# A change to a kernel

A Trainium2 kernel in Tile. Each change is traced through the code before it is run; then its result is given, and at the end why.

## The inputs

From the reference program:

~~~python
kernel_name = 'mk_seq_postln_d1_jaxref_r8_7bf0c0'
~~~

The reference program's inputs, by name, type and shape:

~~~text
L0_attn_x: float32 [4, 1024, 128]
L0_attn_Wq: float32 [128, 128]
L0_attn_bq: float32 [128]
L0_attn_Wk: float32 [128, 128]
L0_attn_bk: float32 [128]
L0_attn_Wv: float32 [128, 128]
L0_attn_bv: float32 [128]
L0_attn_Wa: float32 [16, 128]
L0_attn_ba: float32 [16]
L0_attn_Wb: float32 [16, 128]
L0_attn_bb: float32 [16]
L0_attn_conv_q: float32 [128, 1, 4]
L0_attn_conv_k: float32 [128, 1, 4]
L0_attn_conv_v: float32 [128, 1, 4]
L0_attn_Wo: float32 [128, 128]
L0_attn_bo: float32 [128]
L0_ffn_in_proj_w: float32 [384, 128]
L0_ffn_in_proj_b: float32 [384]
L0_ffn_out_w: float32 [128, 128]
L0_ffn_out_b: float32 [128]
L0_ffn_gate_w: float32 [8, 128]
L0_ffn_gate_b: float32 [8]
L0_ffn_w1: float32 [8, 512, 128]
L0_ffn_b1: float32 [8, 512]
L0_ffn_w2: float32 [8, 128, 512]
L0_ffn_b2: float32 [8, 128]
L0_ffn_ln1_g: float32 [128]
L0_ffn_ln1_b: float32 [128]
L0_ffn_ln2_g: float32 [128]
L0_ffn_ln2_b: float32 [128]
~~~

## The kernel

This version passes the check below. Lines that stand in the diff are not repeated here, as marked.

~~~python
from contextlib import ExitStack
import concourse.bass as bass
import concourse.tile as tile
from concourse import mybir
from concourse._compat import with_exitstack
from concourse.masks import make_identity
F32 = mybir.dt.float32
AF = mybir.ActivationFunctionType
ALU = mybir.AluOpType
AX = mybir.AxisListType
ADD, SUB, MUL = ALU.add, ALU.subtract, ALU.mult
P = 128
B, N, C = 4, 1024, 128
H, DH = 16, 8
HD = DH // 2
# ... lines 16 to 29 stand in the diff
    const = ctx.enter_context(tc.tile_pool(name="const", bufs=1))
    pa = ctx.enter_context(tc.tile_pool(name="pa", bufs=1))
    pr = ctx.enter_context(tc.tile_pool(name="pr", bufs=1))
    pl = ctx.enter_context(tc.tile_pool(name="pl", bufs=1))
    psum = ctx.enter_context(
        tc.tile_pool(name="psum", bufs=2, space=bass.MemoryType.PSUM)
    )
    dram = ctx.enter_context(
# ... lines 38 to 44 stand in the diff
    make_identity(nc, ident)
    wqkv = ct([P, 3, C], "wqkv")
    nc.sync.dma_start(wqkv, d["wqkvT"])
    bqkv = ct([P, 3], "bqkv")
    nc.sync.dma_start(bqkv, d["bqkv"])
    cw = ct([P, 3, KC], "cw")
    nc.sync.dma_start(cw, d["cw"])
    wab0 = ct([P, 2, H], "wab0")
    nc.sync.dma_start(wab0, d["wabT"])
    bab = ct([P, 2], "bab")
    nc.sync.dma_start(bab, d["bab"])
    diag = ct([P, 3, KC, P], "diag")
    for i in range(3):
        for j in range(KC):
            nc.vector.tensor_scalar(
                diag[:, i, j, :], ident, cw[:, i, j : j + 1], None, MUL
            )
    wab = ct([P, 2, H, 2], "wab")
    for f in range(2):
        nc.vector.tensor_copy(wab[:, :, :, f], wab0)
    ones = ct([P, P], "ones")
    nc.vector.memset(ones, 1.0)
    eps_ln = ct([P, 4], "eps_ln")
# ... lines 68 to 80 stand in the diff
    rows = {}
    for name in ("bo", "out_b", "ln1_g", "ln1_b", "ln2_g", "ln2_b"):
# ... lines 83 to 96 stand in the diff
        for name, t in rows.items():
# ... lines 98 to 123 stand in the diff
        xT = pa.tile([P, B, T], F32, tag="xT", name=f"xT{c}")
        nc.scalar.copy(xT, ps)
        z = pa.tile([P, 3, B, T + 3], F32, tag="z", name=f"z{c}", bufs=2)
        zs[c] = z
        for i in range(3):
            ps = psum.tile([P, B, T], F32, tag="pa", name=f"ps_z{c}_{i}")
            nc.tensor.matmul(ps, lhsT=wqkv[:, i, :], rhs=xT, start=True, stop=True)
            nc.scalar.activation(
                z[:, i, :, 2 : T + 2], ps, AF.Silu, bias=bqkv[:, i : i + 1]
            )
        zf = z.rearrange("p i b t -> p (i b) t")
        if c == 0:
            nc.gpsimd.memset(zf[:, :, 0:2], 0.0)
        else:
            before_z = zs[c - 1].rearrange("p i b t -> p (i b) t")
            nc.gpsimd.tensor_copy(zf[:, :, 0:2], before_z[:, :, T : T + 2])
            nc.gpsimd.tensor_copy(before_z[:, :, T + 2 : T + 3], zf[:, :, 2:3])
        if c == NCHUNK - 1:
            nc.gpsimd.memset(zf[:, :, T + 2 : T + 3], 0.0)
        ps = psum.tile([P, 2, T], F32, tag="pa", name=f"ps_g{c}")
        for b in range(B):
            for i in range(2):
                nc.tensor.matmul(
                    ps[32 * b : 32 * b + 32, i, :],
                    lhsT=wab[:, i, :, :],
                    rhs=xT[:, b, :],
# ... lines 150 to 166 stand in the diff
                nc.tensor.matmul(
                    ps,
                    lhsT=diag[:, i, j, :],
                    rhs=z[:, i, :, j : j + T],
# ... lines 171 to 181 stand in the diff
                    nc.tensor.matmul(
                        ps[32 * b : 32 * b + 32, :],
                        lhsT=ones[:, 0:32],
                        rhs=sq[:, b, :],
                        start=True,
# ... lines 187 to 357 stand in the diff
        return pl.tile(shape, F32, tag=name.rstrip("0123456789"), name=name, bufs=bufs)
    def layernorm(r, y):
        st = small([P, B, 6], "ln_st", 2)
        mv = small([P, B, 2], "ln_mv", 2)
        for s in range(B):
            nc.vector.bn_stats(st[:, s, :], r[:, s, :])
            nc.vector.bn_aggr(mv[:, s, :], st[:, s, :])
        rs = small([P, B], "ln_rs", 2)
        nc.gpsimd.tensor_tensor(rs, mv[:, :, 1], eps_ln, ADD)
        nc.gpsimd.tensor_tensor(rs, rs, neg_half, ALU.pow)
        nm = small([P, B], "ln_nm", 2)
        nc.vector.scalar_tensor_tensor(nm, mv[:, :, 0], -1.0, rs, MUL, MUL)
        for s in range(B):
            nc.scalar.activation(
                y[:, s, :],
                r[:, s, :],
                AF.Identity,
                bias=nm[:, s : s + 1],
                scale=rs[:, s : s + 1],
            )
# ... lines 378 to 407 stand in the diff
        transposed(x1, x1T, c, "x1T")
# ... lines 409 to 420 stand in the diff
                qkv[:, None, :, C : 2 * C].to_broadcast([P, 2, B, C]),
                MUL,
            )
            nc.vector.tensor_reduce(
                sc[:, s : s + 2],
                prod.rearrange("p s t (h e) -> p s t h e", e=DH),
                AX.X,
                ADD,
            )
        mx = small([P, B, H], f"mx{c}")
        nc.vector.tensor_reduce(
            mx, sc.rearrange("p s t h -> p s h t"), AX.X, ALU.max
        )
        nc.vector.tensor_tensor(
            sc, sc, mx[:, :, None, :].to_broadcast([P, B, B, H]), SUB
        )
        nc.scalar.activation(sc, sc, AF.Exp, scale=float(DH) ** -0.5)
        den = small([P, B, H], f"den{c}")
        nc.vector.tensor_reduce(den, sc.rearrange("p s t h -> p s h t"), AX.X, ADD)
        nc.vector.reciprocal(den, den)
        nc.vector.tensor_tensor(
            sc, sc, den[:, :, None, :].to_broadcast([P, B, B, H]), MUL
# ... lines 443 to 449 stand in the diff
                    sc[:, s + i, :, :, None].to_broadcast([P, B, H, DH]),
                    qkv[:, :, 2 * C : 3 * C].rearrange("p t (h e) -> p t h e", e=DH),
                    MUL,
                )
            gp.tensor_tensor(prod[:, :, 0:2], prod[:, :, 0:2], prod[:, :, 2:4], ADD)
            gp.tensor_tensor(cx[:, s : s + 2], prod[:, :, 0], prod[:, :, 1], ADD)
        cxT = tile2k(f"cxT{c}")
        transposed(cx, cxT, c, "cxT")
        x1b = tile2k(f"x1b{c}")
        gp.tensor_tensor(x1b, x1, row(rows["out_b"]), ADD)
        ps = psum.tile([P, B, C], F32, tag="pc", name=f"ps_ao{c}")
        for s in range(B):
            nc.tensor.matmul(
                ps[:, s, :], lhsT=cxT[:, s, :], rhs=out_w, start=True, stop=True
            )
        r2 = tile2k(f"r2_{c}")
        nc.vector.tensor_tensor(r2, ps, x1b, ADD)
        x2 = tile2k(f"x2_{c}", "x2", 2)
        layernorm(r2, x2)
        gp.tensor_tensor(x2, x2, row(rows["ln1_g"]), MUL)
# ... lines 470 to 476 stand in the diff
            )
        pb = small([P, B, E], f"pb{c}")
        nc.vector.tensor_tensor(
            pb, ps, gate_b[:, None, :].to_broadcast([P, B, E]), ADD
        )
        g4 = small([P, B], f"gm{c}")
        nc.vector.tensor_reduce(g4, pb, AX.X, ALU.max)
        nc.vector.tensor_tensor(pb, pb, g4[:, :, None].to_broadcast([P, B, E]), SUB)
        nc.scalar.activation(pb, pb, AF.Exp)
        g5 = small([P, B], f"gs{c}")
        nc.vector.tensor_reduce(g5, pb, AX.X, ADD)
        nc.vector.reciprocal(g5, g5)
        nc.vector.tensor_tensor(pb, pb, g5[:, :, None].to_broadcast([P, B, E]), MUL)
        gt_ = small([P, B, E, E], f"gt{c}")
        eq = small([P, B, E, E], f"eq{c}")
        other = pb[:, :, None, :].to_broadcast([P, B, E, E])
        own = pb[:, :, :, None].to_broadcast([P, B, E, E])
        nc.vector.tensor_tensor(gt_, other, own, ALU.is_gt)
        nc.vector.tensor_tensor(eq, other, own, ALU.is_equal)
        nc.vector.tensor_tensor(
            eq, eq, before[:, None, :, :].to_broadcast([P, B, E, E]), MUL
        )
        nc.vector.tensor_tensor(gt_, gt_, eq, ADD)
        cb = small([P, B, E], f"cb{c}", 2)
        nc.vector.tensor_reduce(cb, gt_, AX.X, ADD)
        nc.vector.tensor_scalar(cb, cb, 1.5, None, ALU.is_lt)
        nc.vector.tensor_tensor(cb, cb, pb, MUL)
        g6 = small([P, B], f"gd{c}")
        nc.vector.tensor_reduce(g6, cb, AX.X, ADD)
        nc.vector.reciprocal(g6, g6)
        nc.vector.tensor_tensor(cb, cb, g6[:, :, None].to_broadcast([P, B, E]), MUL)
        routed[c] = (x1, x2, x2T, cb)
# ... lines 509 to 522 stand in the diff
            )
# ... lines 524 to 540 stand in the diff
                    AF.Relu,
                    bias=b1[:, e, f : f + 1],
                )
                hs.append(h)
            ps = psum.tile([P, B, C], F32, tag="pc", name=f"ps_m{c}_{e}")
            for s in range(B):
                for f in range(NF):
# ... lines 548 to 554 stand in the diff
            m = tile2k(f"m{c}_{e}", "m", 2)
            nc.vector.tensor_tensor(
                m, ps, cb[:, :, e : e + 1].to_broadcast([P, B, C]), MUL
            )
            gp.tensor_tensor(acc, acc, m, ADD)
        y = tile2k(f"y{c}")
        layernorm(acc, y)
        gp.tensor_tensor(y, y, row(rows["ln2_g"]), MUL)
        gp.tensor_tensor(y, y, row(rows["ln2_b"]), ADD)
        gp.tensor_tensor(y, y, x1, ADD)
        res = tile2k(f"res{c}")
        layernorm(y, res)
        nc.sync.dma_start(
            out[:, c * T : (c + 1) * T, :].rearrange("b t c -> t b c"), res
        )
    project(0)
    project(1)
    prepare(0)
    load_layer_weights()
    for c in range(NCHUNK):
        if c + 2 < NCHUNK:
            project(c + 2)
        if c + 1 < NCHUNK:
            prepare(c + 1)
        if c > 0:
            attend(c - 1)
# ... lines 581 to 586 stand in the diff
def _arrays(i):
    import numpy as np
    i = {n.removeprefix("L0_"): np.asarray(v) for n, v in i.items()}
    def at(n):
        return i["attn_" + n]
    def ff(n):
        return i["ffn_" + n]
    def heads(v):
        return np.tile(np.repeat(v, 2), B)
    a = {
        "x": at("x"),
        "wqkvT": np.stack([at(n).T for n in ("Wq", "Wk", "Wv")], 1),
        "bqkv": np.stack([at(n) for n in ("bq", "bk", "bv")], 1),
# ... lines 600 to 608 stand in the diff
        "b1T": ff("b1").reshape(E, NF, P).transpose(2, 0, 1),
        "w2T": ff("w2").transpose(2, 0, 1).reshape(NF, P, E, C).transpose(1, 2, 0, 3),
        "b2": ff("b2"),
        "bo": at("bo"),
    }
    for n in ("out_b", "gate_b", "ln1_g", "ln1_b", "ln2_g", "ln2_b"):
        a[n] = ff(n)
    return {n: np.ascontiguousarray(v) for n, v in a.items()}
def kernel(**inputs):
    import concourse.bacc as bacc
    from concourse.bass_utils import run_bass_kernel_spmd
    nc = bacc.Bacc("TRN2", target_bir_lowering=False, num_devices=1)
    arrays, aps = {}, {}
    for n, v in _arrays(inputs).items():
        arrays[f"in_{n}"] = v
        aps[n] = nc.dram_tensor(
            f"in_{n}", v.shape, mybir.dt.from_np(v.dtype), kind="ExternalInput"
        ).ap()
    out = nc.dram_tensor("out", (B, N, C), F32, kind="ExternalOutput").ap()
    with tile.TileContext(nc) as tc:
        delta_moe_kernel(tc, aps, out)
    r = run_bass_kernel_spmd(nc, [arrays], core_ids=[0])
    return r.results[0]["out"]
~~~

## The check

Each version is built for the chip and then run in the instruction-level simulator with its race detector on. The run must end, and the outputs must be finite and agree with the reference within bounds. A version can fail by a data race, a semaphore race, a deadlock, NaN or inf, wrong values, a read of memory that it has not written, or a refusal by the build. The simulator fills memory that was never written with NaN and refuses most reads of bytes that still belong to an earlier tile. Tile gives a tile its slot at its first write; tiles of one tag take their slots in the order in which the code first writes them, while other ready work may be reordered; a deadlock over slots is found when the kernel is built.

## Change 1, to the kernel above

~~~diff
--- before.py
+++ after.py
@@ -16,14 +16,19 @@
 KC = 4
 T = 128
 NCHUNK = N // T
-J = 4
+J = 8
 NB = T // J
+BN = B * NB
 PAIRS = J * (J - 1) // 2
+ROWS = PAIRS + J
 SUBB = 4
+HALF = NB // 2
 E, F = 8, 512
 NF = F // P
 def pair(j, i):
     return j * (j - 1) // 2 + i
+def row_of(j):
+    return j * (j + 1) // 2
 @with_exitstack
 def delta_moe_kernel(ctx: ExitStack, tc: tile.TileContext, d: dict, out: bass.AP):
     nc = tc.nc
@@ -38,7 +43,7 @@
         tc.tile_pool(name="bounce", bufs=2, space=bass.MemoryType.DRAM)
     )
     def work(name):
-        return pr.tile([P, DH * T], F32, tag="work", name=name, bufs=4)
+        return pr.tile([P, 1536], F32, tag="work", name=name, bufs=3)
     def ct(shape, name):
         return const.tile(shape, F32, tag=name, name=name)
     ident = ct([P, P], "ident")
@@ -68,13 +73,11 @@
     nc.vector.memset(eps_ln, 1e-5)
     neg_half = ct([P, 4], "neg_half")
     nc.vector.memset(neg_half, -0.5)
-    w1 = ct([P, E, F], "w1")
-    w2 = ct([P, E, NF, C], "w2")
     b1 = ct([P, E, NF], "b1")
     b2 = ct([E, C], "b2")
-    wo = ct([P, DH, 2, C], "wo")
+    wo = ct([P, C], "wo")
     in_w = ct([P, 3 * C], "in_w")
-    in_b = ct([1, 3 * C], "in_b")
+    in_b = ct([P, 3 * C], "in_b")
     out_w = ct([P, C], "out_w")
     gate_w = ct([P, E], "gate_w")
     gate_b = ct([P, E], "gate_b")
@@ -83,14 +86,9 @@
         rows[name] = ct([P, C], name)
     before = ct([P, E, E], "before")
     def load_layer_weights():
-        nc.gpsimd.memset(wo, 0.0)
-        for b in range(B):
-            for f in range(2):
-                nc.sync.dma_start(
-                    wo[32 * b + f : 32 * b + 32 : 2, :, b % 2, :], d["woT"]
-                )
+        nc.sync.dma_start(wo, d["woT"])
         nc.sync.dma_start(in_w, d["in_wT"])
-        nc.sync.dma_start(in_b, d["in_b"])
+        nc.sync.dma_start(in_b, d["in_b"].partition_broadcast(P))
         nc.sync.dma_start(out_w, d["out_wT"])
         nc.sync.dma_start(gate_w, d["gate_wT"])
         nc.sync.dma_start(gate_b, d["gate_b"].partition_broadcast(P))
@@ -98,26 +96,64 @@
             nc.sync.dma_start(t, d[name].partition_broadcast(P))
         nc.sync.dma_start(b1, d["b1T"])
         nc.sync.dma_start(b2, d["b2"])
-        for e in range(E):
-            nc.sync.dma_start(w1[:, e, :], d["w1T"][:, e, :])
-            nc.sync.dma_start(w2[:, e, :, :], d["w2T"][:, e, :, :])
         nc.gpsimd.memset(before, 0.0)
         for e in range(1, E):
             nc.gpsimd.memset(before[:, e, 0:e], 1.0)
-    tinv = []
+    head_sum = ct([P, H, 2], "head_sum")
+    nc.gpsimd.memset(head_sum, 1.0)
+    nc.gpsimd.affine_select(
+        out=head_sum,
+        in_=head_sum,
+        compare_op=ALU.is_ge,
+        fill=0.0,
+        base=0,
+        pattern=[[-DH, H], [0, 2]],
+        channel_multiplier=1,
+    )
+    nc.gpsimd.affine_select(
+        out=head_sum,
+        in_=head_sum,
+        compare_op=ALU.is_ge,
+        fill=0.0,
+        base=DH - 1,
+        pattern=[[DH, H], [0, 2]],
+        channel_multiplier=-1,
+    )
+    spread = ct([P, H, DH], "spread")
+    nc.gpsimd.memset(spread, 0.0)
+    for b in range(B):
+        nc.gpsimd.affine_select(
+            out=spread[32 * b : 32 * b + 32],
+            in_=spread[32 * b : 32 * b + 32],
+            compare_op=ALU.not_equal,
+            fill=1.0,
+            base=0,
+            pattern=[[-2, H], [0, DH]],
+            channel_multiplier=1,
+        )
+    def spread_heads(ps, t):
+        for b in range(B):
+            nc.tensor.matmul(
+                ps[:, b, :],
+                lhsT=spread[32 * b : 32 * b + 32],
+                rhs=t[32 * b : 32 * b + 32],
+                start=True,
+                stop=True,
+                tile_position=(32 * b, 0),
+            )
+    decay = []
     for n in range(2):
-        t = ct([P, NB, J, J], f"tinv{n}")
+        t = ct([P, NB, J, J + 1], f"decay{n}")
         nc.gpsimd.memset(t, 0.0)
         for j in range(J):
-            nc.gpsimd.memset(t[:, :, j, j], 1.0)
-        tinv.append(t)
-    xts, zs, gates = {}, {}, {}
+            nc.gpsimd.memset(t[:, :, j, j + 1], 1.0)
+        decay.append(t)
+    zs, gates = {}, {}
     def project(c):
-        xt = pa.tile([P, B, C], F32, tag="xt", name=f"xt{c}", bufs=4)
+        xt = pa.tile([P, B, C], F32, tag="xt", name=f"xt{c}", bufs=2)
         nc.sync.dma_start(
             xt, d["x"][:, c * T : (c + 1) * T, :].rearrange("b t c -> t b c")
         )
-        xts[c] = xt
         ps = psum.tile([P, B, T], F32, tag="pa", name=f"ps_xT{c}")
         for b in range(B):
             nc.tensor.transpose(ps[:, b, :], xt[:, b, :], ident)
@@ -150,17 +186,23 @@
                     start=True,
                     stop=True,
                 )
-        g = pr.tile([P, 2, T], F32, tag="gates", name=f"gates{c}", bufs=3)
+        g = pr.tile([P, 2, T], F32, tag="gates", name=f"gates{c}", bufs=2)
         for i in range(2):
             nc.scalar.activation(
                 g[:, i, :], ps[:, i, :], AF.Sigmoid, bias=bab[:, i : i + 1]
             )
         gates[c] = g
     pre = {}
+    def over(t, m):
+        return t[:, None, :].to_broadcast([P, m, t.shape[-1]])
     def prepare(c):
+        gp = nc.gpsimd
         z = zs.pop(c)
-        bounce = dram.tile([3, B, P, T], F32, tag="bounce", name=f"bounce{c}")
-        rn = pr.tile([P, 2, T], F32, tag="rn", name=f"rn{c}")
+        bounce = dram.tile([5, B, P, T], F32, tag="bounce", name=f"bounce{c}", bufs=3)
+        def leave(i, t):
+            nc.sync.dma_start(bounce[i].rearrange("b c t -> c b t"), t)
+        rn = pr.tile([P, 2, T], F32, tag="rn", name=f"rn{c}", bufs=2)
+        ys = []
         for i in range(3):
             ps = psum.tile([P, B, T], F32, tag="pa", name=f"ps_c{c}_{i}")
             for j in range(KC):
@@ -171,11 +213,11 @@
                     start=(j == 0),
                     stop=(j == KC - 1),
                 )
-            y = pa.tile([P, B, T], F32, tag="conv", name=f"conv{c}_{i}", bufs=2)
+            y = pa.tile([P, B, T], F32, tag="conv", name=f"conv{c}_{i}", bufs=4)
+            ys.append(y)
             nc.scalar.activation(y, ps, AF.Silu)
-            nc.sync.dma_start(bounce[i].rearrange("b c t -> c b t"), y)
             if i < 2:
-                sq = pa.tile([P, B, T], F32, tag="conv", name=f"sq{c}_{i}", bufs=2)
+                sq = pa.tile([P, B, T], F32, tag="conv", name=f"sq{c}_{i}", bufs=4)
                 nc.scalar.activation(sq, y, AF.Square)
                 ps = psum.tile([P, T], F32, tag="pa", name=f"ps_n{c}_{i}")
                 for b in range(B):
@@ -187,171 +229,248 @@
                         stop=True,
                     )
                 nc.scalar.activation(rn[:, i, :], ps, AF.Sqrt)
-        q = pr.tile([P, HD, T], F32, tag="q", name=f"q{c}", bufs=2)
-        k = pr.tile([P, DH, T], F32, tag="k", name=f"k{c}", bufs=2)
-        v = pr.tile([P, HD, T], F32, tag="v", name=f"v{c}", bufs=2)
+        leave(0, ys[0])
+        nc.vector.tensor_scalar(rn, rn, 1e-6, None, ADD)
+        nc.vector.reciprocal(rn, rn)
+        a, bb = gates[c][:, 0, :], gates.pop(c)[:, 1, :]
+        av = a.rearrange("p (n j) -> p n j", j=J)
+        dt = decay[c % 2]
+        gp.tensor_copy(dt[:, :, 0, 0], av[:, :, 0])
+        for j in range(1, J):
+            gp.tensor_tensor(
+                dt[:, :, j, 0 : j + 1],
+                dt[:, :, j - 1, 0 : j + 1],
+                av[:, :, j : j + 1].to_broadcast([P, NB, j + 1]),
+                MUL,
+            )
+        nb = pr.tile([P, NB, J], F32, tag="nb", name=f"nb{c}")
+        gp.tensor_scalar(nb, bb.rearrange("p (n j) -> p n j", j=J), -1.0, None, MUL)
+        nbg = pr.tile([P, NB, J], F32, tag="nbg", name=f"nbg{c}")
+        gp.tensor_tensor(nbg, nb, dt[:, :, :, 0], MUL)
+        last = pr.tile([P, NB, J], F32, tag="last", name=f"last{c}")
+        gp.tensor_copy(last, dt[:, :, J - 1, 1 : J + 1])
+        coef = pr.tile([P, NB, PAIRS], F32, tag="coef", name=f"coef{c}")
+        for j in range(1, J):
+            gp.tensor_tensor(
+                coef[:, :, pair(j, 0) : pair(j, j)],
+                dt[:, :, j, 1 : j + 1],
+                nb[:, :, j : j + 1].to_broadcast([P, NB, j]),
+                MUL,
+            )
+        def spread_by(out, t, y, name):
+            ps = psum.tile([P, B, T], F32, tag="pa", name=f"ps_{name}{c}")
+            spread_heads(ps, t)
+            nc.vector.tensor_tensor(out, ps, y, MUL)
+        def flat(t):
+            return t.rearrange("p n j -> p (n j)")
+        k = pa.tile([P, B, T], F32, tag="k", name=f"k{c}")
+        spread_by(k, rn[:, 1, :], ys[1], "rk")
+        leave(1, k)
+        x = pa.tile([P, 2, B, T], F32, tag="x", name=f"x{c}")
+        spread_by(x[:, 0], flat(nbg), k, "nbg")
+        spread_by(x[:, 1], bb, ys[2], "b")
+        kd = pa.tile([P, B, T], F32, tag="kd", name=f"kd{c}")
+        spread_by(kd, flat(last), k, "last")
+        leave(2, kd)
+        kv = k.rearrange("p b (n j) -> p (b n) j", j=J)
+        ps = psum.tile([P, NB * PAIRS], F32, tag="pa", name=f"ps_kk{c}")
+        for g in range(2):
+            kk = work(f"kk{c}_{g}")[:, 0 : BN // 2 * PAIRS]
+            kk = kk.rearrange("p (n q) -> p n q", q=PAIRS)
+            cut = slice(g * BN // 2, (g + 1) * BN // 2)
+            for j in range(1, J):
+                gp.tensor_tensor(
+                    kk[:, :, pair(j, 0) : pair(j, j)],
+                    kv[:, cut, 0:j],
+                    kv[:, cut, j : j + 1].to_broadcast([P, BN // 2, j]),
+                    MUL,
+                )
+            for m in range(2):
+                b = 2 * g + m
+                nc.tensor.matmul(
+                    ps[32 * b : 32 * b + 32, :],
+                    lhsT=head_sum,
+                    rhs=kk[:, m * NB : (m + 1) * NB, :],
+                    start=True,
+                    stop=True,
+                    tile_position=(0, 32 * b),
+                )
+        nl = coef.rearrange("p n q -> p (n q)")
+        nc.vector.tensor_tensor(nl, ps, nl, MUL)
+        nlc = pa.tile([P, B, NB * PAIRS], F32, tag="nlc", name=f"nlc{c}")
+        for b in range(B):
+            ps = psum.tile([P, NB * PAIRS], F32, tag="pa", name=f"ps_nl{c}_{b}")
+            nc.tensor.matmul(
+                ps,
+                lhsT=spread[32 * b : 32 * b + 32],
+                rhs=nl[32 * b : 32 * b + 32],
+                start=True,
+                stop=True,
+                tile_position=(32 * b, 0),
+            )
+            nc.scalar.copy(nlc[:, b, :], ps)
+        nlv = nlc.rearrange("p b (n q) -> p (b n) q", q=PAIRS)
+        xv = x.rearrange("p x b (n j) -> p x (b n) j", j=J)
+        for j in range(1, J):
+            t = work(f"row{c}_{j}")[:, 0 : 2 * BN * (j + 1)]
+            t = t.rearrange("p (x n i) -> p x n i", x=2, i=j + 1)
+            nc.scalar.copy(t[:, :, :, j], xv[:, :, :, j])
+            gp.tensor_tensor(
+                t[:, :, :, 0:j],
+                xv[:, :, :, 0:j],
+                nlv[:, None, :, pair(j, 0) : pair(j, j)].to_broadcast([P, 2, BN, j]),
+                MUL,
+            )
+            nc.vector.tensor_reduce(xv[:, :, :, j], t, AX.X, ADD)
+        leave(3, x[:, 0])
+        leave(4, x[:, 1])
+        def rows_of(i, n):
+            return bounce[i].rearrange("b (h e) t -> (b h) e t", e=n)
+        ks = pr.tile([P, DH, T], F32, tag="kd_r", name=f"kd_r{c}", bufs=2)
+        for f in range(2):
+            nc.sync.dma_start(ks[f::2], rows_of(2, DH))
+        w = work(f"w{c}")[:, 0 : DH * T].rearrange("p (e t) -> p e t", e=DH)
+        for f in range(2):
+            nc.sync.dma_start(w[f::2], rows_of(3, DH))
+        u0 = pr.tile([P, HD, T], F32, tag="u0", name=f"u0_{c}", bufs=2)
+        nc.sync.dma_start(u0, rows_of(4, HD))
+        wt = pr.tile([P, T, DH], F32, tag="wt", name=f"wt{c}", bufs=2)
+        nc.scalar.copy(wt.rearrange("p t e -> p e t"), w)
+        pre[c] = (dt, rn, bounce, ks, u0, wt)
+    def ring(name):
+        return psum.tile([P, HALF, HD * DH + HD * J], F32, tag="su", name=name)
+    current = [None]
+    found = {}
+    def recur(c):
+        dt, rn, bounce, ks, u0, wt = pre.pop(c)
+        if c == 0:
+            current[0] = ring("su_first")
+            nc.vector.memset(current[0][:, 0, 0 : HD * DH], 0.0)
+        st = pr.tile([P, NB, DH, HD], F32, tag="st", name=f"st{c}")
+        ut = pr.tile([P, T, HD], F32, tag="ut", name=f"ut{c}")
+        for n in range(NB):
+            if n % SUBB == 0:
+                z1 = pr.tile(
+                    [P, SUBB, HD, J, DH + 1], F32, tag="z1", name=f"z1_{c}_{n}", bufs=2
+                )
+                for m in range(SUBB):
+                    nc.scalar.copy(
+                        z1[:, m, :, :, DH], u0[:, :, (n + m) * J : (n + m + 1) * J]
+                    )
+            su = current[0]
+            here = su[:, n % HALF, :]
+            s = here[:, 0 : HD * DH].rearrange("p (d e) -> p d e", e=DH)
+            u = here[:, HD * DH :].rearrange("p (d j) -> p d j", j=J)
+            cut = slice(n * J, (n + 1) * J)
+            z1n = z1[:, n % SUBB]
+            nc.vector.tensor_tensor(
+                z1n[:, :, :, 0:DH],
+                s[:, :, None, :].to_broadcast([P, HD, J, DH]),
+                wt[:, None, cut, :].to_broadcast([P, HD, J, DH]),
+                MUL,
+            )
+            nc.vector.tensor_reduce(u, z1n, AX.X, ADD)
+            final = c == NCHUNK - 1 and n == NB - 1
+            if not final:
+                p3 = pr.tile(
+                    [P, HD, DH, J + 1], F32, tag="p3", name=f"p3_{c}_{n}", bufs=2
+                )
+                nc.vector.tensor_scalar(
+                    p3[:, :, :, J], s, dt[:, n, J - 1, 0:1], None, MUL
+                )
+                nc.vector.tensor_tensor(
+                    p3[:, :, :, 0:J],
+                    u[:, :, None, :].to_broadcast([P, HD, DH, J]),
+                    ks[:, None, :, cut].to_broadcast([P, HD, DH, J]),
+                    MUL,
+                )
+                if n % HALF == HALF - 1:
+                    current[0] = ring(f"su{c}_{n}")
+                nc.vector.tensor_reduce(
+                    current[0][:, (n + 1) % HALF, 0 : HD * DH].rearrange(
+                        "p (d e) -> p d e", e=DH
+                    ),
+                    p3,
+                    AX.X,
+                    ADD,
+                )
+            if n % HALF == HALF - 1:
+                m = n + 1 - HALF
+                nc.scalar.copy(
+                    st[:, m : m + HALF].rearrange("p n e d -> p n d e"),
+                    su[:, :, 0 : HD * DH].rearrange("p n (d e) -> p n d e", e=DH),
+                )
+                nc.scalar.copy(
+                    ut[:, m * J : (m + HALF) * J, :].rearrange(
+                        "p (n j) d -> p n d j", j=J
+                    ),
+                    su[:, :, HD * DH :].rearrange("p n (d j) -> p n d j", j=J),
+                )
+        found[c] = (dt, rn, bounce, st, ut)
+    outs = {}
+    def output(c):
+        gp = nc.gpsimd
+        dt, rn, bounce, st, ut = found.pop(c)
+        q = pr.tile([P, HD, T], F32, tag="q", name=f"q{c}")
         nc.sync.dma_start(q, bounce[0].rearrange("b (h e) t -> (b h) e t", e=HD))
+        k = pr.tile([P, DH, T], F32, tag="k_r", name=f"k_r{c}")
         for f in range(2):
             nc.sync.dma_start(
                 k[f::2], bounce[1].rearrange("b (h e) t -> (b h) e t", e=DH)
             )
-        nc.sync.dma_start(v, bounce[2].rearrange("b (h e) t -> (b h) e t", e=HD))
-        nc.vector.tensor_scalar(rn, rn, 1e-6, None, ADD)
-        nc.vector.reciprocal(rn, rn)
-        def over(t, m):
-            return t[:, None, :].to_broadcast([P, m, T])
-        gp = nc.gpsimd
-        gp.tensor_tensor(k, k, over(rn[:, 1, :], DH), MUL)
-        gp.tensor_tensor(q, q, over(rn[:, 0, :], HD), MUL)
-        a, bb = gates[c][:, 0, :], gates[c][:, 1, :]
-        def by_step(t):
-            return t.rearrange("p (n j) -> p j n", j=J)
-        av = by_step(a)
-        dp = pr.tile([P, PAIRS, NB], F32, tag="dp", name=f"dp{c}")
-        gt = pr.tile([P, T], F32, tag="gt", name=f"gt{c}", bufs=2)
-        gv = by_step(gt)
-        gp.tensor_copy(gv[:, 0, :], av[:, 0, :])
-        for j in range(1, J):
-            if j > 1:
-                gp.tensor_tensor(
-                    dp[:, pair(j, 0) : pair(j, j - 1), :],
-                    dp[:, pair(j - 1, 0) : pair(j - 1, j - 1), :],
-                    av[:, j : j + 1, :].to_broadcast([P, j - 1, NB]),
-                    MUL,
-                )
-            gp.tensor_copy(dp[:, pair(j, j - 1), :], av[:, j, :])
-            gp.tensor_tensor(gv[:, j, :], gv[:, j - 1, :], av[:, j, :], MUL)
-        nb = pr.tile([P, T], F32, tag="nb", name=f"nb{c}")
-        gp.tensor_scalar(nb, bb, -1.0, None, MUL)
-        nbv = by_step(nb)
-        nbg = pr.tile([P, T], F32, tag="nbg", name=f"nbg{c}")
-        gp.tensor_tensor(nbg, nb, gt, MUL)
-        dl = pr.tile([P, T], F32, tag="dl", name=f"dl{c}")
-        dlv = by_step(dl)
-        gp.tensor_copy(dlv[:, 0 : J - 1, :], dp[:, pair(J - 1, 0) : PAIRS, :])
-        gp.memset(dlv[:, J - 1, :], 1.0)
-        kg = pr.tile([P, DH, T], F32, tag="kg", name=f"kg{c}", bufs=2)
-        gp.tensor_tensor(kg, k, over(nbg, DH), MUL)
-        kd = pr.tile([P, DH, T], F32, tag="kd", name=f"kd{c}", bufs=2)
-        gp.tensor_tensor(kd, k, over(dl, DH), MUL)
-        kv = k.rearrange("p e (n j) -> p j n e", j=J)
-        nl = pr.tile([P, PAIRS, NB], F32, tag="nl", name=f"nl{c}")
-        for j in range(1, J):
-            kk = work(f"kk{c}_{j}")[:, 0 : (J - 1) * NB * DH]
-            kk = kk.rearrange("p (j n e) -> p j n e", j=J - 1, e=DH)
+        qt = pr.tile([P, T, HD], F32, tag="qt", name=f"qt{c}")
+        gp.tensor_tensor(
+            qt.rearrange("p t d -> p d t"), q, over(rn[:, 0, :], HD), MUL
+        )
+        qg = pr.tile([P, NB, J, HD], F32, tag="qg", name=f"qg{c}")
+        qtv = qt.rearrange("p (n j) d -> p n j d", j=J)
+        gp.tensor_tensor(
+            qg, qtv, dt[:, :, :, 0:1].to_broadcast([P, NB, J, HD]), MUL
+        )
+        utv = ut.rearrange("p (n j) d -> p n j d", j=J)
+        qu = pr.tile([P, NB, ROWS], F32, tag="qu", name=f"qu{c}")
+        for j in range(J):
+            t = work(f"qu{c}_{j}")[:, 0 : NB * (j + 1) * HD]
+            t = t.rearrange("p (n i d) -> p n i d", n=NB, d=HD)
             gp.tensor_tensor(
-                kk[:, 0:j],
-                kv[:, 0:j],
-                kv[:, j : j + 1].to_broadcast([P, j, NB, DH]),
+                t,
+                utv[:, :, 0 : j + 1, :],
+                qtv[:, :, j : j + 1, :].to_broadcast([P, NB, j + 1, HD]),
                 MUL,
             )
-            nc.vector.tensor_reduce(
-                nl[:, pair(j, 0) : pair(j, j), :], kk[:, 0:j], AX.X, ADD
-            )
-        gp.tensor_tensor(nl, nl, dp, MUL)
-        for j in range(1, J):
-            row = nl[:, pair(j, 0) : pair(j, j), :]
+            mine = qu[:, :, row_of(j) : row_of(j + 1)]
+            nc.vector.tensor_reduce(mine, t, AX.X, ADD)
+            gp.tensor_tensor(mine, mine, dt[:, :, j, 1 : j + 2], MUL)
+        o = pr.tile([P, DH, T], F32, tag="o", name=f"o{c}")
+        ov = o.rearrange("p e (n j) -> p n e j", j=J)
+        kv = k.rearrange("p e (n j) -> p n e j", j=J)
+        for j in range(J):
+            w = HD + j + 1
+            t = work(f"o{c}_{j}")[:, 0 : NB * DH * w]
+            t = t.rearrange("p (n e w) -> p n e w", n=NB, w=w)
             gp.tensor_tensor(
-                row, row, nbv[:, j : j + 1, :].to_broadcast([P, j, NB]), MUL
-            )
-        ti = tinv[c % 2]
-        tv = ti.rearrange("p n j i -> p j i n")
-        for j in range(1, J):
-            gp.tensor_copy(tv[:, j, 0:j, :], nl[:, pair(j, 0) : pair(j, j), :])
-            for m in range(1, j):
-                tmp = pr.tile([P, J, NB], F32, tag="subst", name=f"subst{c}_{j}_{m}")
-                gp.tensor_tensor(
-                    tmp[:, 0:m, :],
-                    tv[:, m, 0:m, :],
-                    nl[:, pair(j, m), None, :].to_broadcast([P, m, NB]),
-                    MUL,
-                )
-                gp.tensor_tensor(
-                    tv[:, j, 0:m, :], tv[:, j, 0:m, :], tmp[:, 0:m, :], ADD
-                )
-        pre[c] = (q, k, v, a, bb, gt, kg, kd, ti)
-    state = [None]
-    outs = {}
-    def recur(c):
-        q, k, v, a, bb, gt, kg, kd, ti = pre.pop(c)
-        if c == 0:
-            s = pr.tile([P, HD, DH], F32, tag="s_first", name="s_first", bufs=2)
-            nc.vector.memset(s, 0.0)
-            state[0] = s
-        start = state[0]
-        u = pr.tile([P, HD, T], F32, tag="u", name=f"u{c}", bufs=2)
-        for n in range(NB):
-            if n % SUBB == 0:
-                p1 = pr.tile(
-                    [P, SUBB, HD, J, DH + 1], F32, tag="p1", name=f"p1_{c}_{n}", bufs=2
-                )
-                cut = slice(n * J, (n + SUBB) * J)
-                nc.vector.tensor_tensor(
-                    p1[:, :, :, :, DH],
-                    v[:, :, cut].rearrange("p d (n j) -> p n d j", j=J),
-                    bb[:, cut]
-                    .rearrange("p (n j) -> p n j", j=J)[:, :, None, :]
-                    .to_broadcast([P, SUBB, HD, J]),
-                    MUL,
-                )
-            s = state[0]
-            cut = slice(n * J, (n + 1) * J)
-            p1n = p1[:, n % SUBB]
-            nc.vector.tensor_tensor(
-                p1n[:, :, :, 0:DH],
-                s[:, :, None, :].to_broadcast([P, HD, J, DH]),
-                kg[:, :, cut]
-                .rearrange("p e j -> p j e")[:, None, :, :]
-                .to_broadcast([P, HD, J, DH]),
+                t[:, :, :, 0:HD],
+                st,
+                qg[:, :, j : j + 1, :].to_broadcast([P, NB, DH, HD]),
                 MUL,
             )
-            w = pr.tile([P, HD, J], F32, tag="w", name=f"w{c}_{n}", bufs=3)
-            nc.vector.tensor_reduce(w, p1n, AX.X, ADD)
-            p3 = pr.tile([P, HD, DH, J + 1], F32, tag="p3", name=f"p3_{c}_{n}", bufs=3)
-            nc.vector.tensor_scalar(
-                p3[:, :, :, J], s, gt[:, (n + 1) * J - 1 : (n + 1) * J], None, MUL
-            )
-            p2 = pr.tile([P, HD, J, J], F32, tag="p2", name=f"p2_{c}_{n}", bufs=3)
-            nc.vector.tensor_tensor(
-                p2,
-                ti[:, n, None, :, :].to_broadcast([P, HD, J, J]),
-                w[:, :, None, :].to_broadcast([P, HD, J, J]),
+            gp.tensor_tensor(
+                t[:, :, :, HD:w],
+                kv[:, :, :, 0 : j + 1],
+                qu[:, :, None, row_of(j) : row_of(j + 1)].to_broadcast(
+                    [P, NB, DH, j + 1]
+                ),
                 MUL,
             )
-            nc.vector.tensor_reduce(u[:, :, cut], p2, AX.X, ADD)
-            nc.vector.tensor_tensor(
-                p3[:, :, :, 0:J],
-                u[:, :, None, cut].to_broadcast([P, HD, DH, J]),
-                kd[:, None, :, cut].to_broadcast([P, HD, DH, J]),
-                MUL,
-            )
-            last = n == NB - 1
-            s2 = pr.tile(
-                [P, HD, DH],
-                F32,
-                tag="s_first" if last else "s",
-                name=f"s{c}_{n}",
-                bufs=2 if last else 3,
-            )
-            nc.vector.tensor_reduce(s2, p3, AX.X, ADD)
-            state[0] = s2
-        o = pr.tile([P, DH, T], F32, tag="o", name=f"o{c}")
-        for r in range(HD):
-            st = work(f"st{c}_{r}").rearrange("p (e t) -> p e t", e=DH)
-            nc.gpsimd.tensor_tensor(
-                st, u[:, r : r + 1, :].to_broadcast([P, DH, T]), k, MUL
-            )
-            for e in range(DH):
-                nc.vector.tensor_tensor_scan(
-                    st[:, e, :], a, st[:, e, :], start[:, r, e : e + 1], MUL, ADD
-                )
-            qr = q[:, r : r + 1, :].to_broadcast([P, DH, T])
-            if r == 0:
-                nc.gpsimd.tensor_tensor(o, st, qr, MUL)
-            else:
-                nc.gpsimd.tensor_tensor(st, st, qr, MUL)
-                nc.gpsimd.tensor_tensor(o, o, st, ADD)
-        outs[c] = o
+            nc.vector.tensor_reduce(ov[:, :, :, j], t, AX.X, ADD)
+        back = dram.tile([2, B, P, T], F32, tag="back", name=f"back{c}")
+        oc = pr.tile([P, 2, B, T], F32, tag="oc", name=f"oc{c}")
+        for f in range(2):
+            nc.sync.dma_start(
+                back[f].rearrange("b (h e) t -> (b h) e t", e=DH), o[f::2]
+            )
+            nc.sync.dma_start(oc[:, f], back[f].rearrange("b c t -> c b t"))
+        outs[c] = oc
     def tile2k(name, tag="tmp", bufs=4):
         return pl.tile([P, B, C], F32, tag=tag, name=name, bufs=bufs)
     def small(shape, name, bufs=1):
@@ -378,30 +497,32 @@
     def row(t):
         return t[:, None, :].to_broadcast([P, B, C])
     def transposed(t, y, c, name):
-        ps = psum.tile([P, B, P], F32, tag="pt", name=f"ps_{name}{c}")
+        ps = psum.tile([P, B, P], F32, tag="pa", name=f"ps_{name}{c}")
         for s in range(B):
             nc.tensor.transpose(ps[:, s, :], t[:, s, :], ident)
         nc.scalar.copy(y, ps)
     routed = {}
     def attend(c):
         gp = nc.gpsimd
-        o = outs.pop(c)
-        xt = xts.pop(c)
+        oc = outs.pop(c)
+        xt = pa.tile([P, B, C], F32, tag="xt", name=f"xt_again{c}", bufs=2)
+        nc.sync.dma_start(
+            xt, d["x"][:, c * T : (c + 1) * T, :].rearrange("b t c -> t b c")
+        )
         xb = tile2k(f"xb{c}")
         gp.tensor_tensor(xb, xt, row(rows["bo"]), ADD)
         r1 = tile2k(f"r1_{c}")
-        for g in range(2):
-            ps = psum.tile([P, 2, C], F32, tag="pc", name=f"ps_y{c}_{g}")
-            for e in range(DH):
+        ps = psum.tile([P, B, C], F32, tag="pc", name=f"ps_y{c}")
+        for b in range(B):
+            for f in range(2):
                 nc.tensor.matmul(
-                    ps,
-                    lhsT=o[64 * g : 64 * g + 64, e, :],
-                    rhs=wo[64 * g : 64 * g + 64, e, :, :],
-                    start=(e == 0),
-                    stop=(e == DH - 1),
-                )
-            sl = slice(2 * g, 2 * g + 2)
-            nc.vector.tensor_tensor(r1[:, sl, :], ps, xb[:, sl, :], ADD)
+                    ps[:, b, :],
+                    lhsT=oc[:, f, b, :],
+                    rhs=wo,
+                    start=(f == 0),
+                    stop=(f == 1),
+                )
+        nc.vector.tensor_tensor(r1, ps, xb, ADD)
         x1 = tile2k(f"x1_{c}", "x1", 2)
         layernorm(r1, x1)
         x1T = tile2k(f"x1T{c}")
@@ -409,12 +530,11 @@
         qkv = pl.tile([P, B, 3 * C], F32, tag="qkv", name=f"qkv{c}")
         for s in range(B):
             ps = psum.tile([P, 3 * C], F32, tag="pc", name=f"ps_qkv{c}_{s}")
-            nc.tensor.matmul(ps, lhsT=x1T[:, s, :], rhs=in_w, start=True, stop=False)
-            nc.tensor.matmul(ps, lhsT=ones[0:1, :], rhs=in_b, start=False, stop=True)
-            nc.scalar.copy(qkv[:, s, :], ps)
+            nc.tensor.matmul(ps, lhsT=x1T[:, s, :], rhs=in_w, start=True, stop=True)
+            nc.vector.tensor_tensor(qkv[:, s, :], ps, in_b, ADD)
         sc = small([P, B, B, H], f"sc{c}")
         for s in range(0, B, 2):
-            prod = work(f"prod{c}_{s}").rearrange("p (s t c) -> p s t c", s=2, c=C)
+            prod = work(f"prod{c}_{s}")[:, 0 : 2 * B * C].rearrange("p (s t c) -> p s t c", s=2, c=C)
             gp.tensor_tensor(
                 prod,
                 qkv[:, s : s + 2, None, 0:C].to_broadcast([P, 2, B, C]),
@@ -443,7 +563,7 @@
         )
         cx = tile2k(f"cx{c}")
         for s in range(0, B, 2):
-            prod = work(f"ctxp{c}_{s}").rearrange("p (s t c) -> p s t c", s=2, c=C)
+            prod = work(f"ctxp{c}_{s}")[:, 0 : 2 * B * C].rearrange("p (s t c) -> p s t c", s=2, c=C)
             for i in range(2):
                 gp.tensor_tensor(
                     prod[:, i].rearrange("p t (h e) -> p t h e", e=DH),
@@ -470,7 +590,7 @@
         gp.tensor_tensor(x2, x2, row(rows["ln1_b"]), ADD)
         x2T = tile2k(f"x2T{c}", "x2T", 2)
         transposed(x2, x2T, c, "x2T")
-        ps = psum.tile([P, B, E], F32, tag="pt", name=f"ps_gate{c}")
+        ps = psum.tile([P, B, E], F32, tag="pa", name=f"ps_gate{c}")
         for s in range(B):
             nc.tensor.matmul(
                 ps[:, s, :], lhsT=x2T[:, s, :], rhs=gate_w, start=True, stop=True
@@ -509,14 +629,14 @@
     def experts(c):
         gp = nc.gpsimd
         x1, x2, x2T, cb = routed.pop(c)
-        ps = psum.tile([E, B, P], F32, tag="pt", name=f"ps_cbT{c}")
+        ps = psum.tile([E, B, P], F32, tag="pa", name=f"ps_cbT{c}")
         for s in range(B):
             nc.tensor.matmul(
                 ps[:, s, :], lhsT=cb[:, s, :], rhs=ident, start=True, stop=True
             )
         cbT = tile2k(f"cbT{c}")[0:E]
         nc.scalar.copy(cbT, ps)
-        ps = psum.tile([P, B, C], F32, tag="pt", name=f"ps_b2{c}")
+        ps = psum.tile([P, B, C], F32, tag="pa", name=f"ps_b2{c}")
         for s in range(B):
             nc.tensor.matmul(
                 ps[:, s, :], lhsT=cbT[:, s, :], rhs=b2, start=True, stop=True
@@ -524,17 +644,21 @@
         acc = tile2k(f"acc{c}", "acc", 1)
         nc.vector.tensor_tensor(acc, ps, x2, ADD)
         for e in range(E):
+            w1 = pl.tile([P, F], F32, tag="w1", name=f"w1_{c}_{e}", bufs=3)
+            nc.sync.dma_start(w1, d["w1T"][:, e, :])
+            w2 = pl.tile([P, NF, C], F32, tag="w2", name=f"w2_{c}_{e}", bufs=3)
+            nc.sync.dma_start(w2, d["w2T"][:, e, :, :])
             hs = []
             for f in range(NF):
                 ps = psum.tile([P, B * P], F32, tag="ph", name=f"ps_h{c}_{e}_{f}")
                 nc.tensor.matmul(
                     ps,
-                    lhsT=w1[:, e, f * P : (f + 1) * P],
+                    lhsT=w1[:, f * P : (f + 1) * P],
                     rhs=x2T.rearrange("p s t -> p (s t)"),
                     start=True,
                     stop=True,
                 )
-                h = pl.tile([P, B, P], F32, tag="h", name=f"h{c}_{e}_{f}", bufs=6)
+                h = pl.tile([P, B, P], F32, tag="h", name=f"h{c}_{e}_{f}", bufs=5)
                 nc.scalar.activation(
                     h.rearrange("p s t -> p (s t)"),
                     ps,
@@ -548,7 +672,7 @@
                     nc.tensor.matmul(
                         ps[:, s, :],
                         lhsT=hs[f][:, s, :],
-                        rhs=w2[:, e, f, :],
+                        rhs=w2[:, f, :],
                         start=(f == 0),
                         stop=(f == NF - 1),
                     )
@@ -581,6 +705,7 @@
         if c > 1:
             experts(c - 2)
         recur(c)
+        output(c)
     attend(NCHUNK - 1)
     for c in range(NCHUNK - 2, NCHUNK):
         experts(c)
@@ -600,9 +725,9 @@
         "cw": np.stack([at(n)[:, 0, :] for n in ("conv_q", "conv_k", "conv_v")], 1),
         "wabT": np.stack([at("Wa").T, at("Wb").T], 1),
         "bab": np.stack([heads(at("ba")), heads(at("bb"))], 1),
-        "woT": at("Wo").T.reshape(H, DH, C),
+        "woT": at("Wo").T,
         "in_wT": ff("in_proj_w").T,
-        "in_b": ff("in_proj_b")[None],
+        "in_b": ff("in_proj_b"),
         "out_wT": ff("out_w").T,
         "gate_wT": ff("gate_w").T,
         "w1T": ff("w1").transpose(2, 0, 1),
~~~

### Trace

1. Hunks in order.
- Constants: `J` 4→8, so `NB`=16, `BN`=64, `PAIRS`=28, `ROWS`=36, `HALF`=8.
- `work`: [P,1536], bufs 3.
- Resident `w1`, `w2` removed; `wo` is [P,C]; `in_b` is [P,384], broadcast by DMA.
- New constants `head_sum`, `spread`, `decay`; helper `spread_heads` writes `ps[:, b, :]` with `tile_position=(32*b, 0)`.
- `project`: `xt` bufs 2, `gates` bufs 2.
- `prepare`: `bounce` has 5 planes and bufs 3, `rn` bufs 2, `conv` bufs 4; new `coef`, `k`, `x`, `kd`, `nlc`, `kd_r`, `u0`, `wt`; PSUM tag `pa`.
- `recur`: state lives in new PSUM tag `su`.
- `output`: new, with DRAM tile `back` and SBUF tile `oc`.
- `attend`, `experts`: tag `pt` becomes `pa`; `xt` reloaded; `w1`/`w2` per expert with bufs 3; `h` bufs 5.
- Loop calls `output(c)`; host shapes of `woT` and `in_b` change.

2. PSUM banks. The tags are `pa`, `pc`, `ph` and `su`, two slots each. `su` holds `HALF * (HD*DH + HD*J)` = 8 × 64 = 512 fp32, which is 2 KiB. `ps_kk` and `ps_nl` hold 16 × 28 = 448 fp32. [P,B,T] is 512 fp32. Eight banks of eight are taken, and every matmul output fits one bank.

3. Views of `work`, limit 1536 floats.
- `kk`: 32 × 28 = 896.
- `row` at j=7: 2 × 64 × 8 = 1024.
- `w`: 1024.
- `qu` at j=7: 16 × 8 × 4 = 512.
- `o` at j=7: w=12, 16 × 8 × 12 = 1536, exactly the tile.
- `prod`: 1024.

None runs past the end.

4. SBUF per partition, from the printed tiles, in KiB.
- const: about 21 (diag 6, decay 2 × 4.5, rows 3, in_w and in_b 3, wqkv 1.5, the rest small); closer to 27 with padding.
- `pa`: xt 4, xT 2, z 2 × 6.2, conv 8, k 2, x 4, kd 2, nlc 7, about 41.5.
- `pr`: work 18, gates 2, rn 2, nb/nbg/last 1.5, coef 1.75, kd_r 8, u0 4, wt 8, st 2, ut 2, z1 2 × 4.5, p3 2.3, q 2, k_r 4, qt 2, qg 2, qu 2.25, o 4, oc 4, about 81.
- `pl`: tmp 8, x1 4, x2 4, x2T 4, acc 2, m 4, h 10, w1 6, w2 6, qkv 6, small tiles about 5, about 59.

The total is near 208 KiB, the usable figure in the Trainium skill, "SBUF — State Buffer". That is close, so step 5 redoes it in bytes.

5. Bytes.
- const: ident 512, wqkv 1536, bqkv 12, cw 48, wab0 128, bab 8, diag 6144, wab 256, ones 512, eps/neg_half 32, b1 128, b2 512, wo 512, in_w 1536, in_b 1536, out_w 512, gate_w/b 64, rows 3072, before 256, head_sum 128, spread 512, decay 9216 = 27172.
- `pa`: 4096+2048+12576+8192+2048+4096+2048+7168 = 42272.
- `pr`: 18432+2048+2048+1536+1792+8192+4096+8192+2048+2048+9216+2304+2048+4096+2048+2048+2304+4096+4096 = 82688.
- `pl` large tiles: 54 × 1024 = 55296. Small tiles: sc 1024, mx/den 512, gt/eq 2048, pb 128, cb 256, ln about 320, g 48 = 4336.

The sum is 211764 against about 212,800. About 1 KiB remains before rounding of the small tiles. It fits narrowly, and the exact padding is not printed, so a space refusal stays possible.

6. Slots. The order is project(0), project(1), prepare(0), then project(2).
- `gates`, bufs 2: gates2 takes the slot of gates0, whose last reader is in prepare(0).
- `conv`: y0, sq0, y1, sq1, y2 are five tiles in four slots. y2 takes whichever slot frees first: sq0 after `ps_n`, or y0 after `leave(0, ys[0])`. Neither depends on y2.
- `rn`, bufs 2: rn(c+1) is written in prepare(c+1) while rn(c) lives to output(c). rn(c-1) was released in output(c-1), earlier in code order.
- `decay[c % 2]`: prepare(c+1) overwrites the tile last read in output(c-1), which is traced before it.
- `oc`, bufs 1: attend(c-1) reads it before output(c) rewrites it.
- `su`: at n=7 the new ring takes slot two while the old ring is copied out. At n=15 the third ring waits on the copies from n=7, which need nothing later.
- `h`, bufs 5: four are live per expert.

No cycle forms.

7. Written before read?
- `su`: state column 0 comes from the memset or the reduce at n=7/15, columns 1..7 from the reduces. `u` is written on every trip. The final trip n=15 needs no successor, and columns 0..7 of that ring are filled by then.
- `z1[..., DH]` is written by the four copies, and `0:DH` on each trip.
- `dt` is fully memset. Row j writes columns 0..j and leaves the 1 at j+1 standing.
- `bounce` planes 0 to 4 each get a `leave`.
- `ps_kk`: b=0..3 cover all four quadrants as column tiles with `start=True`.

Each VectorE instruction in `recur` has at most one PSUM tensor input, and GpSimd touches only SBUF tiles (`st`, `ut` are copies).

8. `spread_heads`. Does it put several row tiles into one bank? `ps = psum.tile([P, B, T], ...)` is one 2 KiB bank. The loop issues four matmuls back to back:
- b=0: tile (0,0), columns 0..127.
- b=1: tile (32,0), columns 128..255.
- b=2: tile (64,0), columns 256..383.
- b=3: tile (96,0), columns 384..511.

`lhsT=spread[32*b : 32*b+32]` has 128 free elements, so every output covers partitions 0..127, all four quadrants. The Trainium skill, "TensorE: Matmul & The Clock Gate", states that matmuls in distinct row groups run concurrently, a few nanoseconds apart. The Trainium skill, "PSUM — Partial Sum Buffer", states that different row tiles may not access one bank at once, that software must synchronise them, and that such writes raise the collision error from four fp32 columns upward. Each write here is 128 columns wide. Tile gives two TensorE instructions queue order only, so no semaphore stands between them. The first occurrence is `spread_by(k, rn[:, 1, :], ys[1], "rk")` in prepare(0), followed by `nbg`, `b` and `last`. This is an unsynchronised same-bank pair on every schedule.

9. The neighbouring `ps_nl{c}_{b}` loop also uses row tiles, but each b gets its own `psum.tile`. Live tiles hold separate banks, and slot reuse waits for `nc.scalar.copy(nlc[:, b, :], ps)`. That loop is clean. The removed `ps_y{c}_{g}` code likewise gave each 64-row group its own tile. The new `ps_y` uses full-height operands and closes group b before b+1 starts.

10. Arithmetic, briefly. Lines 171 to 181 and 187, which fix the remaining arguments of the `ps_n` matmul, are left out. `head_sum[p,h,:]` is 1 for 8h ≤ p ≤ 8h+7. `spread` picks partition 2h of each quadrant, counted as the builder counts channels. `ut[i]·q[j]` weighted by `dt[j, i+1]` times `k[i]` matches the old scan, and both halves f are summed through `wo`. No value fault shows.

11. Weighing. A space refusal would come first, but the byte sum lands under the limit, so it is only possible. The bank conflict of step 8 is certain and arises in the first prepare, ahead of any output. The expected first failure is a PSUM bank conflict among the four row-tile matmuls of `spread_heads`, reported as a data race.

Verdict before the run: it fails with a data race (chance of passing: 14 in 100).

### Result

The version failed with a data race.

~~~text
PsumBankConflict: PSUM bank conflict (core 0): PE WRITE(ps_rk0_292) and the earlier PE WRITE(ps_rk0_292) both use PSUM bank 1, partitions 0-31, and nothing orders them: the earlier instruction is PE instruction #51 and engine PE is only synchronized with PE instructions through #46. PSUM collision: two Tensor Engine matmuls from different row tiles (stationary operands at SBUF partitions 0 and 32, tiling mode 32x128) write the same PSUM bank quadrant (partitions 0-127 and 0-127) without ordering. The PE array runs different row tiles of one tiling mode concurrently; on trn2 this is NRT error 1004 (PSUM_COLLISION) at 4 or more fp32 columns per matmul and silently wrong sums at 1-2 columns.
Prior Instruction I-293 :  PE Matmult wait:S[DVE_49]>=20 out=[dt.float32@ps_rk0_292_set:[[512, 128], [1, 128]]] in=[dt.float32@rn0_228_set+128:[[256, 32], [1, 128]], dt.float32@spread_128_set:[[128, 32], [1, 128]]] start_tensor_calc=True stop_tensor_calc=True tile_size=(32, 128) tile_position=(0, 0) 
Current Instruction I-294 :  PE Matmult out=[dt.float32@ps_rk0_292_set+128:[[512, 128], [1, 128]]] in=[dt.float32@rn0_228_set+8320:[[256, 32], [1, 128]], dt.float32@spread_128_set+4096:[[128, 32], [1, 128]]] start_tensor_calc=True stop_tensor_calc=True tile_size=(32, 128) tile_position=(32, 0) 
~~~

## Trying a fix

Step 8 found this fault: instructions I-293 and I-294 are the b=0 and b=1 matmuls of `spread_heads` into `ps_rk0`, at tile positions (0, 0) and (32, 0), both in bank 1. A repair must give each row tile its own bank, as the `ps_nl` loop does.

~~~diff
--- before.py
+++ after.py
@@ -132,14 +132,13 @@
             channel_multiplier=1,
         )
-    def spread_heads(ps, t):
-        for b in range(B):
-            nc.tensor.matmul(
-                ps[:, b, :],
-                lhsT=spread[32 * b : 32 * b + 32],
-                rhs=t[32 * b : 32 * b + 32],
-                start=True,
-                stop=True,
-                tile_position=(32 * b, 0),
-            )
+    def spread_heads(ps, t, b):
+        nc.tensor.matmul(
+            ps,
+            lhsT=spread[32 * b : 32 * b + 32],
+            rhs=t[32 * b : 32 * b + 32],
+            start=True,
+            stop=True,
+            tile_position=(32 * b, 0),
+        )
     decay = []
     for n in range(2):
@@ -259,7 +258,8 @@
             )
         def spread_by(out, t, y, name):
-            ps = psum.tile([P, B, T], F32, tag="pa", name=f"ps_{name}{c}")
-            spread_heads(ps, t)
-            nc.vector.tensor_tensor(out, ps, y, MUL)
+            for b in range(B):
+                ps = psum.tile([P, T], F32, tag="pa", name=f"ps_{name}{c}_{b}")
+                spread_heads(ps, t, b)
+                nc.vector.tensor_tensor(out[:, b, :], ps, y[:, b, :], MUL)
         def flat(t):
             return t.rearrange("p n j -> p (n j)")
~~~

Two live `pa` tiles hold separate banks. The matmul for b+2 reuses a slot only after VectorE has read the tile of b, which itself waited for that matmul, so row tiles in one bank become ordered. All four uses of `spread_by` are covered. SBUF and PSUM totals stay as they were, and no slot cycle appears. The remaining risk is a fault in the later, so far unrun parts: `recur`, `output` or the narrow tile lifetimes. Chance of passing: 77 in 100.

The patched version passed the check.

The run confirms that with a `[P, T]` tile per quadrant the bank conflict is gone, and that space, slots and values pass the check; the patched version was not run on a chip. It cures the fault. It gives up the four-way overlap of the row tiles, since `pa` has two slots, and the single multiply per `spread_by` becomes four. The words before the run that a repair must give each row tile its own bank are too strict: the tiles of b and b+2 may share a bank here, and the wait for VectorE's read orders their writes.

## Why change 1 failed

The case turns on the rule in the PSUM page that step 8 cites: different row tiles may not write one bank at once unless software orders them, and queue order on TensorE is not enough. At 128 columns a chip would raise the collision error, status 1004 (not run). Before the change there was no `spread_heads`: GpSimd and VectorE applied the norm and the gates in the row layout. The 64-row groups of `ps_y` had a PSUM tile each.

The trace in hindsight. Step 8 decided it, with the rule and the first site.

Step 4 is false at "const: about 21": the byte sum in step 5 is 27172, or 26.5 KiB, before any padding. The sums of step 5 recount to 211764.

Step 10 is false where it calls lines 171 to 181 and 187 left out: they stand in the diff, and line 187 gives the last argument of the `ps_n` matmul, `stop=True`.

The first run left steps 7 and 10 untested, since it stopped in prepare(0). The patched version keeps the tiles, counts and formulas that steps 5, 6, 7 and 10 rest on, and it passed. That settles the doubt about space in step 5. It also bears out step 10 on how `affine_select` counts channels in the slices of `spread`, which the patched version still uses. No second fault showed.

To carry over. When a change adds matmuls whose operands start at different SBUF partition groups (row tiles), check whether their outputs share one PSUM tile and quadrant, even in disjoint columns. If they do and run in one tiling mode, give each row tile its own PSUM tile, let the operands span all 128 partitions, or have a wait or an explicit drain order the writes; queue order alone is not enough.
